# A change to a kernel

A Trainium2 kernel in raw Bass. Each change is traced through the code before it is run; then its result is given, and at the end why.

## The inputs

From the reference program:

~~~python
kernel_name = 'mk_adaln_d2_jaxref_r8_555c92'
~~~

The reference program's inputs, by name, type and shape:

~~~text
L0_attn_x: float32 [2, 1024, 128]
L0_attn_wqkv: float32 [128, 3072]
L0_attn_wo: float32 [1024, 128]
L0_ffn_w1s: float32 [128, 512]
L0_ffn_w2s: float32 [128, 512]
L0_ffn_w3s: float32 [512, 128]
L0_ffn_W1: float32 [8, 128, 512]
L0_ffn_W2: float32 [8, 128, 512]
L0_ffn_W3: float32 [8, 512, 128]
L0_ffn_Wg: float32 [128, 8]
L0_c: float32 [2, 128]
L0_wmod: float32 [128, 768]
L1_attn_wq: float32 [128, 128]
L1_attn_aq: float32 [16, 128]
L1_attn_bq: float32 [128, 16]
L1_attn_wk: float32 [128, 128]
L1_attn_ak: float32 [16, 128]
L1_attn_bk: float32 [128, 16]
L1_attn_wv: float32 [128, 128]
L1_attn_av: float32 [16, 128]
L1_attn_bv: float32 [128, 16]
L1_attn_wo: float32 [128, 128]
L1_attn_ao: float32 [16, 128]
L1_attn_bo: float32 [128, 16]
L1_ffn_gate_w: float32 [8, 128]
L1_ffn_w1: float32 [8, 128, 512]
L1_ffn_w2: float32 [8, 512, 128]
L1_c: float32 [2, 128]
L1_wmod: float32 [128, 768]
~~~

## The kernel

This version passes the check below. Parts that the changes do not touch are left out, as marked.

~~~python
from contextlib import ExitStack
import numpy as np
import concourse.bass as bass
from concourse import mybir
ALU = mybir.AluOpType
ACT = mybir.ActivationFunctionType
F32 = mybir.dt.float32
F16 = mybir.dt.float16
BF16 = mybir.dt.bfloat16
AX_X = mybir.AxisListType.X
P = 128
LAYERS = 2
B, S, D = 2, 1024, 128
TPB = S // P
NT = B * TPB
H = 16
HD0, HD1 = 64, 8
# ... lines 18 to 23 left out
A = 2 ** A_BITS
RING = 4
BANK = 512
EPS = 1e-5
MASKED = -1e30
SA, CA, GA, SB, CB, GB = range(6)
# ... lines 30 to 40 left out
        self.core = core
# ... lines 42 to 44 left out
    def sbuf(self, name, shape, dt):
        return self.enter_context(self.core.nc.sbuf_tensor(self._name(name), shape, dt))
    def psum(self, name, shape, dt=F32):
        return self.enter_context(self.core.nc.psum_tensor(self._name(name), shape, dt))
    def sem(self, name):
        handle = self.enter_context(self.core.nc.semaphore(self._name(name)))
        self.callback(lambda: self.core.nc.gpsimd.sem_clear(handle))
        return handle
# ... lines 53 to 60 left out
        self.identh = top.sbuf("identh", [P, P], F16)
        self.identb = top.sbuf("identb", [P, P], BF16)
        self.causal = top.sbuf("causal", [P, P], BF16)
        self.hT = top.sbuf("hT", [P, NT * P], F32)
# ... lines 65 to 81 left out
        buffers = norm_buffers(s)
        x_in, c_in, loaded, arriving, made, exped, silu_ready, products, step = (
            s.sem(n) for n in ("x_in", "c_in", "loaded", "arriving", "made", "exped", "silu", "products", "step"))
        block = s.block()
        @block.sync
        def _(sp):
            for layer in range(LAYERS):
                sp.dma_start(ct[:, layer], ins[f"L{layer}_cT"]).then_inc(c_in, 16)
            sp.dma_start(c.x[:], ins["L0_attn_x"].rearrange("b (t p) d -> p (b t) d", p=P)).then_inc(x_in, 16)
            for layer in range(LAYERS):
                sp.dma_start(wm[:, layer], ins[f"L{layer}_wmod"]).then_inc(loaded, 16)
            for to, source in later:
                sp.dma_start(to, source).then_inc(arriving, 16)
            sp.wait_ge(arriving, 16 * len(later))
        @block.gpsimd
        def _(pool):
            pool.memset(c.identf[:], 0.0).then_inc(made, 1)
            pool.memset(c.causal[:], 0.0).then_inc(made, 1)
            pool.wait_ge(made, 2)
            pool.affine_select(out=c.identf[:], in_=c.identf[:], compare_op=ALU.not_equal, fill=1.0, base=0,
                               pattern=[[-1, P]], channel_multiplier=1).then_inc(made, 1)
            pool.affine_select(out=c.causal[:], in_=c.causal[:], compare_op=ALU.is_ge, fill=MASKED, base=0,
                               pattern=[[-1, P]], channel_multiplier=1).then_inc(made, 1)
            pool.wait_ge(made, 4)
            pool.tensor_copy(c.identh[:], c.identf[:]).then_inc(made, 1)
            pool.tensor_copy(c.identb[:], c.identf[:]).then_inc(made, 1)
        @block.scalar
        def _(act):
            act.wait_ge(c_in, 16 * LAYERS)
            act.activation(ex[:], ct[:], ACT.Exp, scale=-1.0).then_inc(exped, 1)
# ... lines 112 to 127 left out
        def _(dve):
            dve.wait_ge(exped, 1)
            dve.tensor_scalar(ex[:], ex[:], 1.0, None, ALU.add).then_inc(step, 1)
            dve.wait_ge(step, 1)
            dve.reciprocal(ex[:], ex[:]).then_inc(step, 1)
            dve.wait_ge(step, 2)
            dve.tensor_tensor(silu[:], ex[:], ct[:], ALU.mult).then_inc(silu_ready, 1)
            dve.wait_ge(silu_ready, 1)
            dve.tensor_copy(silu_b[:], silu[:].unsqueeze(3).broadcast_to([P, LAYERS, B, P])).then_inc(silu_ready, 1)
        norm(block, buffers, c, 0, SA, CA, x_ready=(x_in, 16), ident_ready=(made, 4), mod_ready=(step, CLAMPED))
# ... lines 138 to 161 left out
def norm_modulate(core, c, layer, shift, scale, zeros=None):
    with core.scope() as s:
        buffers = norm_buffers(s)
# ... lines 165 to 170 left out
def norm(block, buffers, c, layer, shift, scale, zeros=None, x_ready=None, ident_ready=None, mod_ready=None):
# ... lines 172 to 181 left out
    def _(pool):
        pool.wait_ge(step, 2)
        pool.tensor_tensor(xc[:, halves[1], :], c.x[:, halves[1], :], bcast(mean[:, halves[1]]), ALU.subtract)\
            .then_inc(centered[1], 1)
        if zeros is not None:
            pool.memset(zeros, 0.0)
    @block.vector
    def _(dve):
        wait(dve, x_ready)
        for half in halves:
# ... lines 192 to 198 left out
        for i, half in enumerate(halves):
# ... lines 200 to 203 left out
        for i, half in enumerate(halves):
# ... lines 205 to 207 left out
            for q in range(2 * i, 2 * i + 2):
                part = slice(q * per_bank, (q + 1) * per_bank)
                dve.tensor_tensor(xc[:, part, :], xc[:, part, :], bcast(var[:, part]), ALU.mult).then_inc(xhat, 1)
    @block.scalar
    def _(act):
        for i, half in enumerate(halves):
            act.wait_ge(centered[i], 1)
            act.activation(sq[:, half, :], xc[:, half, :], ACT.Square).then_inc(squared, 1)
        for i, half in enumerate(halves):
# ... lines 217 to 219 left out
        for q in range(4):
            b = q * per_bank // TPB
            act.wait_ge(turned, q + 1)
            act.activation(c.hT[:, q * BANK:(q + 1) * BANK], xT[q][:], ACT.Identity,
                           bias=mod[:, shift, b:b + 1], scale=mod[:, scale, b:b + 1])
    @block.tensor
    def _(pe):
        wait(pe, ident_ready)
        for q in range(4):
            pe.wait_ge(xhat, q + 1)
            for k in range(per_bank):
                last = pe.transpose(xT[q][:, k * P:(k + 1) * P], xc[:, q * per_bank + k, :], c.identf[:])
            last.then_inc(turned, 1)
def project_rope(core, c, b, wqkv, rope, Qp, Kp, V):
    CH = 6
    QK = 4
    HPC = BANK // HD0
    RING = QK
    LAG = 2
    with core.scope() as s:
# ... lines 240 to 246 left out
        (h_ready, projected, rope_read, v_read, roped, hi_done, lo_done, t_done, t_read) = (
            s.sem(n) for n in ("h_ready", "projected", "rope_read", "v_read", "roped", "hi_done", "lo_done",
                               "t_done", "t_read"))
        block = s.block()
        LOOPS = TPB // 2
        @block.tensor
        def _(pe):
            def project(t, a, turns=True):
# ... lines 255 to 280 left out
        def _(dve):
            dve.sem_inc(rope_read, QK)
            dve.sem_inc(lo_done, RING)
            def low_part(t, a, ch):
                dve.wait_ge(hi_done, QK * t + ch + 1)
                dve.tensor_tensor(parts[a][:, ch, :, 1, :], turned[ch % RING][:].rearrange("p h a d -> p h (a d)"),
                                  parts[a][:, ch, :, 0, :], ALU.subtract).then_inc(lo_done, 1)
            def rotate(t, a, first=False):
                for ch in range(QK):
# ... lines 290 to 292 left out
                    src = proj[(a * CH + ch) % 4][:].rearrange("p (h d) -> p h d", h=HPC)
# ... lines 294 to 309 left out
        def _(pool):
            pool.sem_inc(roped, RING)
            with pool.Fori(0, LOOPS, 1) as it:
                for g in range(2 * QK):
                    pool.wait_ge(rope_read, 2 * QK * it + g + 1 + QK)
                    pool.wait_ge(lo_done, 2 * QK * it + g + 1)
                    for half in range(2):
                        last = pool.tensor_tensor(turned[g % RING][:, :, half, :], by_cos[g % RING][:, :, half, :],
                                                  by_sin[g % RING][:, :, 1 - half, :], ALU.add)
                    last.then_inc(roped, 1)
# ... lines 320 to 356 left out
def attend(core, c, U, Qp, Kp, V, ctxT, q_orders, k_heads):
    HW = P // U
    LOOPS = H // U // 2
    TILES = 2 * TPB
    tiles = [(a, i) for a in range(2) for i in ORDER]
    items = [(p, h) for p in range(TILES) for h in range(U)]
    N = len(items)
    width = [(i + 1) * P for _, i in tiles]
# ... lines 365 to 369 left out
    through = [U * sum(chunks[:p + 1]) // 2 for p in range(TILES)]
    INVERT, CONTEXT, COPY, NORMALISE = 2, 3, U + 3, U + 4
    with core.scope() as s:
# ... lines 373 to 386 left out
        (scored, maxed, exped, t_done, inv_made, inv_ready, inv_copied, pv_done, ctx_done) = (
            s.sem(n) for n in ("scored", "maxed", "exped", "t_done", "inv_made", "inv_ready", "inv_copied",
                               "pv_done", "ctx_done"))
        evac = [s.sem(f"evac{i}") for i in range(2)]
        block = s.block()
# ... lines 392 to 417 left out
        def _(sp):
            def load(u, a):
                heads = bass.ds(u * U, U)
# ... lines 421 to 433 left out
        def _(pe):
            def scores(it, n):
# ... lines 436 to 508 left out
        def _(act):
# ... lines 510 to 513 left out
            def exponentials(it, n):
# ... lines 515 to 518 left out
                act.activation(prob[n % 2][:, 0:width[p]], score[n % 2][:, 0:width[p]], ACT.Exp,
                               bias=negmax[:, n % 4:n % 4 + 1], accum_out=total[:, p % 4, h:h + 1])\
# ... lines 521 to 527 left out
def project_out(core, c, b, layer, units, ctxT, wo):
    HALF = S // BANK
    with core.scope() as s:
# ... lines 531 to 533 left out
        summed, gated, turned = (s.sem(n) for n in ("summed", "gated", "turned"))
        block = s.block()
        @block.tensor
        def _(pe):
            for half in range(HALF):
                for u in range(units):
                    last = pe.matmul(y_ps[half][:], wo[:, u, :], ctxT[:, u, half * BANK:(half + 1) * BANK],
                                     start=(u == 0), stop=(u == units - 1))
                last.then_inc(summed, 1)
            for half in range(HALF):
                pe.wait_ge(gated, half + 1)
                for k in range(BANK // P):
                    last = pe.transpose(yT[half][:, k * P:(k + 1) * P], y[half][:, k * P:(k + 1) * P], c.identf[:])
                last.then_inc(turned, 1)
        @block.scalar
        def _(act):
            for half in range(HALF):
                act.wait_ge(summed, half + 1)
                act.activation(y[half][:], y_ps[half][:], ACT.Copy, scale=c.mod[layer][:, GA, b:b + 1])\
                   .then_inc(gated, 1)
        @block.vector
        def _(dve):
            for half in range(HALF):
                dve.wait_ge(turned, half + 1)
                t0 = b * TPB + half * (BANK // P)
                xs = c.x[:, t0:t0 + BANK // P, :].rearrange("p t d -> p (t d)")
                dve.tensor_tensor(xs, yT[half][:], xs, ALU.add)
# ... lines 561 to 563 left out
        self.slot = s.sbuf("slot", [P, NT], mybir.dt.uint32)
# ... lines 565 to 574 left out
def route_top1(core, c, ins, r, zeros, w):
    with core.scope() as s:
# ... lines 577 to 582 left out
        before = s.sbuf("before", [P, P], F32)
        hit = s.sbuf("hit", [P, NT, NE], F32)
        mask = s.sbuf("mask", [P, NE, NT], F32)
        same = s.sbuf("same", [P, NE, NT], F32)
        upto = s.sbuf("upto", [P, NE, NT], F32)
        earlier = s.sbuf("earlier", [P, NE, NT], F32)
# ... lines 589 to 598 left out
        loaded, placed, zeroed, scored, step, ranked, turned = (
            s.sem(n) for n in ("loaded", "placed", "zeroed", "scored", "step", "ranked", "turned"))
        block = s.block()
        @block.sync
        def _(sp):
            sp.dma_start(wg[:], ins["L0_ffn_Wg"]).then_inc(loaded, 16)
            for t0 in range(0, SLOT_TILES, NE):
                sp.dma_start(r.x_sorted[t0 * P:(t0 + NE) * P, :].rearrange("(t p) d -> p t d", p=P),
                             zeros[:, 0:NE, :]).then_inc(zeroed, 16)
            sp.dma_start(w.up[:], ins["L0_ffn_w1s"]).then_inc(zeroed, 16)
            sp.dma_start(w.up2[:], ins["L0_ffn_w2s"]).then_inc(zeroed, 16)
            sp.dma_start(w.down[:], ins["L0_ffn_w3s"].rearrange("(f p) d -> p f d", p=P)).then_inc(zeroed, 16)
            sp.wait_ge(zeroed, 16 * (SLOT_TILES // NE + 3))
# ... lines 612 to 638 left out
        def _(act):
            act.wait_ge(turned, 1)
            for q in range(4):
                act.copy(r.h[:, 4 * q:4 * q + 4, :].rearrange("p t d -> p (t d)"), hx[q][:])
# ... lines 643 to 692 left out
def finish_tokens(dve, c, r, step, sent, q, shared):
    part = slice(4 * q, 4 * q + 4)
# ... lines 695 to 717 left out
        block = s.block()
# ... lines 719 to 832 left out
def shared_expert(core, c, w, first, acc, meanwhile, finish=None):
    CHUNKS = NT * P // BANK // 2
    TPC = BANK // P
    with core.scope() as s:
# ... lines 837 to 841 left out
        upped, gelued, multiplied, y_ready, taken = (
            s.sem(n) for n in ("upped", "gelued", "multiplied", "y_ready", "taken"))
        sent = [s.gpsimd_dma_sem(f"sent{q}") for q in range(4)]
        block = s.block()
        @block.gpsimd
        def _(pool):
            meanwhile(pool, sent)
# ... lines 849 to 871 left out
        def _(act):
            for k in range(CHUNKS * FC):
                act.wait_ge(upped, 2 * k + 1)
                if k >= 2:
                    act.wait_ge(multiplied, k - 1)
                act.activation(gelu[k % 2][:], u_ps[k % 2][:], ACT.Gelu).then_inc(gelued, 1)
        @block.vector
        def _(dve):
            for ch in range(CHUNKS):
                for f in range(FC):
                    k = ch * FC + f
                    dve.wait_ge(gelued, k + 1)
                    dve.wait_ge(upped, 2 * k + 2)
                    dve.tensor_tensor(hidden[ch][:, f, :], u2_ps[f % 2][:], gelu[f % 2][:], ALU.mult).then_inc(multiplied, 1)
            if finish is not None:
                for q in range(first):
                    finish(dve, taken, sent, q, acc[:, q * TPC:(q + 1) * TPC, :])
            for ch in range(CHUNKS):
                dve.wait_ge(y_ready, ch + 1)
                if finish is not None:
                    finish(dve, taken, sent, first + ch, y_ps[ch][:])
# ... lines 893 to 902 stand in the diff
def norm_and_weights(core, c, ins, w):
    RANK = 16
    with core.scope() as s:
        a_qkv = s.sbuf("a_qkv", [RANK, 3, D], F32)
        b_qkv = s.sbuf("b_qkv", [RANK, 3, D], F32)
        a_o = s.sbuf("a_o", [RANK, D], F32)
        b_o = s.sbuf("b_o", [RANK, D], F32)
        w_qkv = s.sbuf("w_qkv", [P, 3, D], F32)
# ... lines 911 to 925 stand in the diff
                sp.dma_start(buffer[:], ins["lora_" + name]).then_inc(loaded, 16)
            sp.dma_start(a_o[:].rearrange("k (g r d) -> k g r d", g=4, r=4),
                         ins["lora_a_o"].rearrange("k g (r z) -> k g r z", r=4)[:, :, :, 0:HD1]).then_inc(loaded, 16)
            padded = ins["lora_w_o"].rearrange("(r z) g d -> g r z d", r=4)
            for g in range(4):
                sp.dma_start(w_o[32 * g:32 * g + 32, :], padded[g, :, 0:HD1, :]).then_inc(loaded, 16)
        @block.tensor
        def _(pe):
            pe.wait_ge(loaded, 16 * LOADS)
            for j in range(3):
                pe.matmul(low_qkv[:, j, :], a_qkv[:, j, :], b_qkv[:, j, :], start=True, stop=True)
            pe.matmul(low_o[:], a_o[:], b_o[:], start=True, stop=True).then_inc(product, 1)
        @block.vector
        def _(dve):
            dve.wait_ge(loaded, 16 * LOADS)
            dve.wait_ge(product, 1)
            dve.scalar_tensor_tensor(out=w_qkv[:, 0:2], in0=low_qkv[:, 0:2], scalar=1.0 / RANK, in1=w_qkv[:, 0:2],
                                     op0=ALU.mult, op1=ALU.add)
            dve.scalar_tensor_tensor(out=w.wv[:], in0=low_qkv[:, 2], scalar=1.0 / RANK, in1=w_qkv[:, 2],
                                     op0=ALU.mult, op1=ALU.add)
            dve.scalar_tensor_tensor(out=w_o[:], in0=low_o[:], scalar=1.0 / RANK, in1=w_o[:],
# ... lines 947 to 955 stand in the diff
    GROUPS = B * 4
    HALF = 4
    E_STEPS = [(0, j) for j in range(4)] + [(1, j) for j in range(8)]
    M_STEPS = [("diagonal", 0), (3, 0), (2, 0), (1, 0), ("diagonal", 1), (7, 1), (6, 1), (5, 1),
               (4, 0), (5, 0), (6, 0), (7, 0)]
    STEPS = len(E_STEPS)
    N = GROUPS * STEPS
    OFF = STEPS + 4
# ... lines 964 to 973 stand in the diff
    def halves_before(e):
        return 2 * (e // STEPS) + (e % STEPS > 3)
    def columns(e):
        half, j = E_STEPS[e % STEPS]
        first = max(j - HALF * half, 0) * P
        return half, j, first, BANK - first
    def diagonal(e):
        half, j = E_STEPS[e % STEPS]
# ... lines 982 to 998 stand in the diff
        PT = [s.sbuf(f"PT{i}", [P, 4, BANK], F32) for i in range(RINGS)]
        parts = [s.sbuf(f"parts{i}", [P, 2, 2, TPB, 3], F32) for i in range(2)]
        low = s.sbuf("low", [P, 2, 2 * TPB], F32)
        low_parts = [s.sbuf(f"low_parts{i}", [P, 2, 2, 2 * TPB], F16) for i in range(2)]
        shift = [s.sbuf(f"shift{i}", [8 * TPB, P], F16) for i in range(2)]
        ctx = [s.sbuf(f"ctx{i}", [P, BANK], F32) for i in range(2)]
        inv = [s.sbuf(f"inv{i}", [P, HALF, 4], F32) for i in range(2)]
        ctxn = s.sbuf("ctxn", [P, NT, D], F32)
        ctxT = s.sbuf("ctxT", [P, BANK], F32)
# ... lines 1008 to 1046 stand in the diff
                    block_ = PT[e % RINGS][:, :, 0:P]
                    pool.affine_select(out=block_, in_=block_, compare_op=ALU.is_ge, fill=0.0, base=0,
# ... lines 1049 to 1071 stand in the diff
                if jobs >= 2:
# ... lines 1073 to 1085 stand in the diff
                                  c.causal[:].unsqueeze(1).broadcast_to([P, HALF, P]), start=True, stop=False)
                    for k in range(HALF):
                        t = (part * HALF + k) * P
                        for a in range(2):
                            rows = slice(ROWS * a, ROWS * (a + 1))
                            last = pe.matmul(out[:, a, k * P:(k + 1) * P], w.QT[rows, 2 * G + p, t:t + P],
                                             w.KT[rows, 2 * G + p, t:t + P], start=False, stop=(k == HALF - 1))
                else:
                    k0, k1 = part * BANK, min(kind * P, (part + 1) * BANK)
                    for a in range(2):
                        rows = slice(ROWS * a, ROWS * (a + 1))
                        t = kind * P
# ... lines 1098 to 1120 stand in the diff
                pe.matmul(out[0:8 * TPB, 0, 0:P], low_parts[G % 2][:].rearrange("p a s t -> p (a s t)"), c.identh[:],
                          start=True, stop=True).then_inc(filled, 1)
            def turn_context(n):
                out = slot()
                pe.wait_ge(ctx_read, n + 1)
                for k in range(HALF):
                    last = pe.transpose(out[:, 0, k * P:(k + 1) * P], ctx[n % 2][:, k * P:(k + 1) * P], c.identf[:])
                last.then_inc(filled, 1)
            def turn_normed(n):
                out = slot()
                b, half = n // 8, n % 2
                pe.wait_ge(taken, taken_by["normed", n])
                for k in range(HALF):
                    last = pe.transpose(out[:, 0, k * P:(k + 1) * P], ctxn[:, b * TPB + half * HALF + k, :], c.identf[:])
                last.then_inc(filled, 1)
            def output(n):
                out = slot()
                b, half = n // 8, n % 2
                pe.wait_ge(taken, taken_by["turned", n])
# ... lines 1140 to 1142 left out
                last.then_inc(filled, 1)
            def products(e):
                b, g = divmod(e // STEPS, 4)
                half, j, first, width = columns(e)
                pe.wait_ge(exped, 4 * (e + 1))
                if diagonal(e):
                    pe.wait_ge(selected, diagonals_until(e))
                if j == 0 and halves_before(e) > 0:
                    pe.wait_ge(ctx_read, halves_before(e))
                for r in range(4):
                    last = pe.matmul(pv[32 * r:32 * r + 32, first:BANK], V[:, b * TPB + j, 4 * g + r, :],
                                     PT[e % RINGS][:, r, 0:width], start=(j == 0), stop=(j == HALF * half + 3))
# ... lines 1155 to 1168 stand in the diff
                    turn_normed(halves_before(e - CTX))
                if last_of_half(e - OUT) and (e - OUT) // STEPS % 4 == 3:
# ... lines 1171 to 1191 stand in the diff
                    if e >= RINGS:
                        act.wait_ge(pv_done, e - RINGS + 1)
                    for r in range(4):
                        n = 4 * e + r
                        act.wait_ge(scored, n + 1)
                        act.activation(PT[e % RINGS][:, r, 0:width], st[n % RINGS][:, 0:width], ACT.Exp)\
                           .then_inc(exped, 1)
                if last_of_half(e - PV_LAG):
                    n = halves_before(e - PV_LAG)
                    act.wait_ge(pv_done, e - PV_LAG + 1)
                    if n >= 2:
                        act.wait_ge(taken, taken_by["normed", n - 2])
                    act.copy(ctx[n % 2][:], pv[:]).then_inc(ctx_read, 1)
        @block.vector
# ... lines 1206 to 1222 stand in the diff
                    dve.wait_ge(maxed, 2)
                if u % STEPS == 0 and p == 0 and G >= 2:
                    dve.wait_ge(lowest, G - 1)
                heads = parts[G % 2][:, :, p]
                src = slot()
                if kind == "diagonal":
                    dve.tensor_reduce(heads[:, :, HALF * part:HALF * (part + 1), 0],
                                      src[:].rearrange("p a (t k) -> p a t k", t=HALF), AX_X, ALU.max,
                                      negate=True).then_inc(taken, 1)
                else:
                    width = min(kind * P - part * BANK, BANK)
                    dve.tensor_reduce(heads[:, :, kind, 1 + part], src[:, :, 0:width], AX_X, ALU.max,
                                      negate=True).then_inc(taken, 1)
            def combine(G):
                dve.wait_ge(taken, jobs)
                if G >= 1:
                    dve.wait_ge(low_lo, G)
                if G >= 2:
                    dve.wait_ge(filled, taken_by["lowest", G - 2])
                dve.tensor_reduce(low[:], parts[G % 2][:].rearrange("p a q t k -> p a (q t) k"), AX_X, ALU.min)\
                   .then_inc(lowest, 1)
                dve.wait_ge(lowest, G + 1)
                hi, lo = low_parts[G % 2][:, :, 0, :], low_parts[G % 2][:, :, 1, :]
                dve.tensor_scalar(hi, low[:], 1.0 / BIG, None, ALU.mult).then_inc(low_hi, 1)
                dve.wait_ge(low_hi, G + 1)
                dve.scalar_tensor_tensor(out=lo, in0=low[:], scalar=1.0 / BIG, in1=hi, op0=ALU.mult,
                                         op1=ALU.subtract).then_inc(low_lo, 1)
            def take_shift(G):
                src = slot()
                if G >= 2:
                    dve.wait_ge(shifted, 16 * SHIFT_DMAS * (G - 1))
                dve.tensor_copy(shift[G % 2][:], src[0:8 * TPB, 0, 0:P]).then_inc(taken, 1)
            def normalise(n):
                b, g, half = n // 8, n // 2 % 4, n % 2
                src = slot()[:, 0, :].rearrange("p (t r d) -> p t r d", t=HALF, r=4)
                if n >= 2:
                    dve.wait_ge(taken, taken_by["normed", n - 2])
                dve.reciprocal(inv[n % 2][:], src[:, :, :, HD1]).then_inc(inverted, 1)
                dve.wait_ge(inverted, n + 1)
                t0 = b * TPB + half * HALF
                dve.tensor_tensor(ctxn[:, t0:t0 + HALF, 32 * g:32 * g + 32].rearrange("p t (r d) -> p t r d", r=4),
                                  src[:, :, :, 0:HD1], inv[n % 2][:].unsqueeze(3).broadcast_to([P, HALF, 4, HD1]),
                                  ALU.mult).then_inc(taken, 1)
            def take_turned(n):
                src = slot()
                dve.tensor_copy(ctxT[:], src[:, 0, :]).then_inc(taken, 1)
            def add_output(n):
                b, half = n // 8, n % 2
                src = slot()
                t0 = b * TPB + half * HALF
                xs = c.x[:, t0:t0 + HALF, :].rearrange("p t d -> p (t d)")
                dve.tensor_tensor(xs, src[:, 0, :], xs, ALU.add).then_inc(taken, 1)
# ... lines 1275 to 1292 stand in the diff
        nc = core.nc
        self.rows = nc.dram_tensor("rows", [NT * P, D + NE], F32).ap()
        self.w_up = [s.sbuf(f"w_up{i}", [P, FF], F32) for i in range(RING)]
        self.w_down = [s.sbuf(f"w_down{i}", [P, FC, D], F32) for i in range(RING)]
        self.staged = [s.sem(f"staged{i}") for i in range(RING)]
        self.slots = nc.dram_tensor("slots", [B, NE, TOPK], mybir.dt.uint32).ap()
def route_experts_choice(core, c, ins, r, out):
    UNROLL = 3
    with core.scope() as s:
# ... lines 1302 to 1304 left out
        same, earlier, own = tables[:, 0:P], tables[:, P:2 * P], tables[:, 2 * P:]
# ... lines 1306 to 1308 left out
        row = s.sbuf("row", [P, NT, D + NE], F32)
# ... lines 1310 to 1324 left out
        slot, high, low = (s.sbuf(n, [P, NT * NE], I32) for n in ("slot", "high", "low"))
        hot_high, hot_low = (s.sbuf(n, [P, NT, NE, A], F16) for n in ("hot_high", "hot_low"))
        spread = s.sbuf("spread", [P, B, NE, A], F32)
# ... lines 1328 to 1334 left out
        loaded, tabled, scored, exped, step, counted, totaled, turned, rowed, stored, listed, hot, linked = (
            s.sem(n) for n in ("loaded", "tabled", "scored", "exped", "step", "counted", "totaled", "turned",
                               "rowed", "stored", "listed", "hot", "linked"))
        block = s.block()
# ... lines 1339 to 1389 left out
        def _(act):
            act.wait_ge(step, 2)
            act.activation(prob[:], prob[:], ACT.Exp).then_inc(exped, 1)
            for q in range(4):
                act.wait_ge(scored, q + 2)
                act.copy(row[:, 4 * q:4 * q + 4, 0:D], hx[q][:].rearrange("p (t d) -> p t d", d=D)).then_inc(rowed, 1)
            act.wait_ge(step, 5)
            act.copy(row[:, :, D:D + NE], prob[:]).then_inc(rowed, 1)
        @block.gpsimd
        def _(pool):
            pool.wait_ge(tabled, 64)
            pool.wait_ge(step, 10)
            numbered = hot_low[:].rearrange("p t e a -> p t (e a)")
            pool.tensor_tensor(numbered, numbered, ids[:].unsqueeze(2).broadcast_to([P, NT, NE * A]), ALU.mult)\
                .then_inc(hot, 1)
        @block.vector
        def _(dve):
# ... lines 1407 to 1443 left out
            value = best[:]
# ... lines 1445 to 1486 left out
def chosen_experts(core, c, ins, r, out):
    LOOPS = NE // RING
    TILES = B * 2
    out_rows = out.rearrange("b s d -> (b s) d")
    with core.scope() as s:
        rows = [s.sbuf(f"rows{i}", [P, TILES, D + NE], F32) for i in range(RING)]
# ... lines 1493 to 1503 left out
        block = s.block()
        @block.sync
        def _(sp):
            with sp.Fori(0, LOOPS - 1, 1) as it:
                for k in range(RING):
                    sp.wait_ge(y_ready, RING * it + k + 1)
                    load_expert(sp, ins, r, RING * (it + 1) + k, k)
        @block.gpsimd
        def _(pool):
            def index(e, i):
                return bass.IndirectOffsetOnAxis(ap=r.token[:, i // 2, e, i % 2:i % 2 + 1], axis=0)
# ... lines 1515 to 1574 left out
        def _(act):
            act.sem_inc(gelued, FC)
            with act.Fori(0, LOOPS, 1) as it:
                for k in range(RING):
                    e = RING * it + k
                    for f in range(FC):
                        act.wait_ge(upped, FC * e + f + 1)
                        act.activation(hidden[k % 2][:, f, :], u_ps[f][:], ACT.Gelu).then_inc(gelued, 1)
# ... lines 1583 to 1610 left out
def block0(core, c, ins):
    with core.scope() as s:
        Qp = s.sbuf("Qp", [P, H, S], F16)
        Kp = s.sbuf("Kp", [P, H, S], F16)
        V = s.sbuf("V", [P, TPB, H * HD0], F32)
# ... lines 1616 to 1629 left out
        norm_modulate(core, c, 0, SB, CB, zeros=acc[:])
# ... lines 1631 to 1651 left out
    core = Core(nc)
# ... lines 1653 to 1657 left out
    half = HD0 // 2
# ... lines 1659 to 1665 left out
def choice_tables():
    part = np.arange(P)
    tile, expert = part // NE, part % NE
    same = (tile[:, None] // TPB == tile // TPB) & (expert[:, None] == expert)
    earlier = same & (tile[:, None] < tile)
# ... lines 1671 to 1708 left out
~~~

## The check

Each version is built for the chip and then run in the instruction-level simulator with its race detector on. The run must end, and the outputs must be finite and agree with the reference within bounds. A version can fail by a data race, a semaphore race, a deadlock, NaN or inf, wrong values, a read of memory that it has not written, or a refusal by the build. The simulator fills memory that was never written with NaN and refuses most reads of bytes that still belong to an earlier tile. The race detector takes semaphore waits and drains, with what follows from them, as order. Queue order serves between TensorE's matmuls and transposes, except in the row-tile case below; on another engine it does not order a compute instruction's write after an earlier compute instruction's read, whatever the distance. It also counts as data races, when nothing orders them, two engines on one PSUM bank and 32-partition quadrant, reads included; two matmuls from different row tiles of one tiling mode into one bank and quadrant; and two Pool instructions in which different Q7 cores both read or both write the same 16 partitions, the cores being counted from each operand's start partition. A wait on an engine's compute instruction covers its earlier compute instructions. Most reads of SBUF or PSUM bytes last written under another tensor's name are refused, padding included.

## Change 1, to the kernel above

~~~diff
--- before.py
+++ after.py
@@ -893,10 +893,14 @@
                 else:
                     dve.tensor_copy(acc[:, (first + ch) * TPC:(first + ch + 1) * TPC, :], y_ps[ch][:])
 BIG = 2.0 ** 14
+ROWS = 64
+SHIFT_ROW = 32
 class Narrow:
     def __init__(self, s):
         self.QT = s.sbuf("QT", [P, B * H // 2, S], F16)
         self.KT = s.sbuf("KT", [P, B * H // 2, S], F16)
+        self.spread = s.sbuf("spread", [P, 2, 2, 4, P], F16)
+        self.big = s.sbuf("big", [P, 1], F32)
         self.wqk = s.sbuf("wqk", [P, 2, D], F32)
         self.wv = s.sbuf("wv", [P, D], F32)
         self.wo = s.sbuf("wo", [P, B, D], F32)
@@ -911,15 +915,31 @@
         w_o = s.sbuf("w_o", [P, D], F32)
         low_qkv = s.psum("low_qkv", [P, 3, D])
         low_o = s.psum("low_o", [P, D])
-        loaded, product, summed = s.sem("loaded"), s.sem("product"), s.sem("summed")
+        loaded, product, summed, cleared = (s.sem(n) for n in ("loaded", "product", "summed", "cleared"))
         buffers = norm_buffers(s)
         block = s.block()
-        norm(block, buffers, c, 1, SA, CA)
         LOADS = 5 + 4
         @block.gpsimd
         def _(pool):
-            pool.memset(w.QT[:].bitcast(F32), 0.0)
-            pool.memset(w.KT[:].bitcast(F32), float(np.array([BIG, BIG], np.float16).view(np.float32)[0]))
+            pool.memset(w.spread[:].rearrange("p j i q k -> p (j i q k)").bitcast(F32), 0.0).then_inc(cleared, 1)
+            pool.memset(w.big[:], 0.0).then_inc(cleared, 1)
+            pool.wait_ge(cleared, 2)
+            pool.memset(w.big[SHIFT_ROW:ROWS], BIG).then_inc(cleared, 1)
+            pool.wait_ge(cleared, 3)
+            pool.memset(w.big[ROWS + SHIFT_ROW:P], BIG).then_inc(cleared, 1)
+            pool.wait_ge(cleared, 4)
+        @block.scalar
+        def _(act):
+            act.wait_ge(cleared, 1)
+            for part in range(2):
+                for pair in range(4):
+                    rows = c.identh[:].rearrange("r (a q d p) -> r a q d p", a=2, q=2, p=4)[:, :, 0, :, pair]\
+                                      .unsqueeze(2).broadcast_to([P, 2, 2, HD1])
+                    to = w.spread[:, 0, part, pair].rearrange("r (a s i d) -> r a s i d", a=2, i=2, d=HD1)
+                    act.copy(to[:, :, 0:2, part, :], rows)
+                    to = w.spread[:, 1, part, pair].rearrange("r (a i s d) -> r a i s d", a=2, s=2, d=HD1)
+                    act.copy(to[:, :, part, :, :], rows)
+        norm(block, buffers, c, 1, SA, CA)
         @block.sync
         def _(sp):
             for buffer, name in ((a_qkv, "a_qkv"), (b_qkv, "b_qkv"), (b_o, "b_o"), (w_qkv, "w_qkv")):
@@ -947,9 +967,10 @@
                                      op0=ALU.mult, op1=ALU.add).then_inc(summed, 1)
             dve.wait_ge(summed, 1)
             for which, scale in ((0, float(HD1) ** -0.5), (1, 1.0)):
-                dve.tensor_scalar(w.wqk[:, which].rearrange("k (a d p) -> k p a d", a=2, p=H // 2),
-                                  w_qkv[:, which].rearrange("k (p a d) -> k p a d", a=2, p=H // 2),
-                                  scale, None, ALU.mult)
+                for q in range(2):
+                    dve.tensor_scalar(w.wqk[:, which].rearrange("k (a q d p) -> k q p a d", a=2, q=2, p=4)[:, q],
+                                      w_qkv[:, which].rearrange("k (q p a d) -> k q p a d", a=2, q=2, p=4)[:, q],
+                                      scale, None, ALU.mult)
             for b in range(B):
                 dve.tensor_tensor(w.wo[:, b, :], w_o[:], c.gate_a[:, b, :], ALU.mult)
 def attend_narrow(core, c, w):
@@ -964,10 +985,9 @@
     PV_LAG, TURN, NORM, CTX, OUT = 2, STEPS, 4, 6, 8
     TOTAL = N + OFF + OUT + 1
     RINGS = 3
-    ROWS = 64
-    SHIFT_ROW = 32
     SLOT_PARTS = ((0, 1, 0, 1), (0, 0, 1, 1))
-    ROW_DMAS = 2 * 4
+    ROW_DMAS = 2 * 2 * 4
+    WARM = 4
     SHIFT_DMAS = 2
     def last_of_half(e):
         return 0 <= e < N and e % STEPS in (3, STEPS - 1)
@@ -982,17 +1002,20 @@
         return j >= HALF * half
     def diagonals_until(e):
         return sum(diagonal(k) for k in range(e + 1))
-    taken_by, jobs_so_far = {}, 0
+    taken_by, jobs_so_far = {}, WARM
     for u in range(TOTAL):
         e = u - OFF
-        jobs_so_far += 2 * (u < N)
-        for name, n, here in (("lowest", (u - TURN) // STEPS, u >= TURN and (u - TURN) % STEPS == 0 and u - TURN < N),
-                              ("normed", halves_before(e - NORM), last_of_half(e - NORM)),
+        jobs_so_far += u < N
+        for name, n, here in (("normed", halves_before(e - NORM), last_of_half(e - NORM)),
                               ("turned", halves_before(e - CTX), last_of_half(e - CTX) and (e - CTX) // STEPS % 4 == 3),
                               ("output", halves_before(e - OUT), last_of_half(e - OUT) and (e - OUT) // STEPS % 4 == 3)):
             if here:
                 jobs_so_far += 1
                 taken_by[name, n] = jobs_so_far
+        jobs_so_far += u < N
+        if u >= TURN and (u - TURN) % STEPS == 0 and u - TURN < N:
+            jobs_so_far += 1
+            taken_by["lowest", (u - TURN) // STEPS] = jobs_so_far
     with core.scope() as s:
         split = s.sbuf("split", [P, 2, 2, B * S], F16)
         V = s.sbuf("V", [P, NT, H, 32], F32)
@@ -1008,39 +1031,63 @@
         mx = [s.psum(f"mx{i}", [P, 2, BANK]) for i in range(2)]
         st = [s.psum(f"st{i}", [P, BANK]) for i in range(RINGS)]
         pv = s.psum("pv", [P, BANK])
-        (projected, hi_done, lo_done, v_copied, cleared, ones_set, filled, taken, maxed, lowest, low_hi, low_lo,
+        (projected, hi_done, lo_done, moved, cleared, bordered, filled, taken, maxed, lowest, low_hi, low_lo,
          shifted, scored, exped, selected, pv_done, ctx_read, inverted) = (
-            s.sem(n) for n in ("projected", "hi_done", "lo_done", "v_copied", "cleared", "ones_set", "filled",
+            s.sem(n) for n in ("projected", "hi_done", "lo_done", "moved", "cleared", "bordered", "filled",
                                "taken", "maxed", "lowest", "low_hi", "low_lo", "shifted", "scored", "exped",
                                "selected", "pv_done", "ctx_read", "inverted"))
-        q_in, k_in = ([s.sem(f"{n}{b}") for b in range(B)] for n in ("q_in", "k_in"))
+        rows_in = [[s.sem(f"rows_in{b}{q}") for q in range(2)] for b in range(B)]
         block = s.block()
-        PROJ = [(b, half, which) for b in range(B) for half in range(2) for which in range(2)]
-        def load_rows(eng, b, which, T, arrived):
+        PROJ = [(b, half, which) for b in range(B) for half in range(2) for which in (1, 0)]
+        MOVES = [(1, half, pair) for half in range(2) for pair in range(2)] + \
+                [(which, half, pair) for pair in (2, 3) for half in range(2) for which in (1, 0)]
+        JOBS = [("project", n) for n in range(4)] + [("move", n) for n in range(len(MOVES))] + \
+               [("values", n) for n in range(4)] + [("project", n) for n in range(4, 8)]
+        FIRST_JOBS = 8
+        def moves_until(n):
+            return sum(kind != "project" for kind, _ in JOBS[:n + 1])
+        def wait_bank(eng, n):
+            kind, k = JOBS[n - RINGS]
+            eng.wait_ge(lo_done, k + 1) if kind == "project" else eng.wait_ge(moved, moves_until(n - RINGS))
+        def load_rows(sp, b, q):
             tokens = slice(b * S, (b + 1) * S)
+            for which, T in ((1, w.KT), (0, w.QT)):
+                for a in range(2):
+                    for slot, part in enumerate(SLOT_PARTS[which]):
+                        row, r = ROWS * a + HD1 * slot, ROWS * a + 32 * q
+                        pair = b * (H // 2) + 4 * q
+                        sp.dma_start(T[row:row + HD1, pair:pair + 4, :], split[r:r + 32, part, which, tokens])\
+                          .then_inc(rows_in[b][q], 16)
+        def load_shift(sp, G):
+            sp.wait_ge(taken, taken_by["lowest", G])
             for a in range(2):
-                for slot, part in enumerate(SLOT_PARTS[which]):
-                    row = ROWS * a + HD1 * slot
-                    eng.dma_start(T[row:row + HD1, b * (H // 2):(b + 1) * (H // 2), :], split[ROWS * a:ROWS * (a + 1), part, which, tokens])\
-                       .then_inc(arrived[b], 16)
+                row = ROWS * a + SHIFT_ROW
+                sp.dma_start(w.QT[row:row + 2, 2 * G:2 * G + 2, :],
+                             shift[G % 2][4 * TPB * a:4 * TPB * (a + 1), :]).then_inc(shifted, 16)
         @block.sync
         def _(sp):
             sp.wait_ge(lo_done, 4)
-            load_rows(sp, 0, 0, w.QT, q_in)
+            load_rows(sp, 0, 1)
+            load_shift(sp, 0)
             sp.wait_ge(lo_done, 8)
-            load_rows(sp, 1, 0, w.QT, q_in)
-            load_rows(sp, 1, 1, w.KT, k_in)
-            for G in range(GROUPS):
-                sp.wait_ge(taken, taken_by["lowest", G])
-                for a in range(2):
-                    row = ROWS * a + SHIFT_ROW
-                    sp.dma_start(w.QT[row:row + 2, 2 * G:2 * G + 2, :],
-                                 shift[G % 2][4 * TPB * a:4 * TPB * (a + 1), :]).then_inc(shifted, 16)
+            load_rows(sp, 1, 0)
+            load_shift(sp, 1)
+            load_rows(sp, 1, 1)
+            for G in range(2, GROUPS):
+                load_shift(sp, G)
         @block.gpsimd
         def _(pool):
             pool.memset(V[:], 0.0).then_inc(cleared, 1)
             pool.wait_ge(cleared, 1)
-            pool.memset(V[:, :, :, HD1:HD1 + 1], 1.0).then_inc(ones_set, 1)
+            pool.memset(V[:, :, :, HD1:HD1 + 1], 1.0).then_inc(cleared, 1)
+            pool.wait_ge(cleared, 2)
+            n = 0
+            for T, value in ((w.QT, 0.0), (w.KT, float(np.array([BIG, BIG], np.float16).view(np.float32)[0]))):
+                for a in range(2):
+                    rows = slice(ROWS * a + SHIFT_ROW, ROWS * (a + 1))
+                    pool.memset(T[rows, 4:].rearrange("p q k -> p (q k)").bitcast(F32), value).then_inc(bordered, 1)
+                    n += 1
+                    pool.wait_ge(bordered, n)
             for e in range(N):
                 if diagonal(e):
                     pool.wait_ge(exped, 4 * (e + 1))
@@ -1049,23 +1096,32 @@
                                        pattern=[[0, 4], [1, P]], channel_multiplier=-1).then_inc(selected, 1)
         @block.tensor
         def _(pe):
-            for n, (b, half, which) in enumerate(PROJ):
+            def job(n):
+                kind, k = JOBS[n]
                 if n >= RINGS:
-                    pe.wait_ge(lo_done, n - RINGS + 1)
-                t0 = b * S + half * BANK
-                pe.matmul(st[n % RINGS][:], w.wqk[:, which, :], c.hT[:, t0:t0 + BANK], start=True, stop=True)\
-                  .then_inc(projected, 1)
-            for q in range(4):
-                n = len(PROJ) + q
-                if q < RINGS:
-                    pe.wait_ge(lo_done, n - RINGS + 1)
+                    wait_bank(pe, n)
+                out = st[n % RINGS]
+                if kind == "project":
+                    b, half, which = PROJ[k]
+                    t0 = b * S + half * BANK
+                    last = pe.matmul(out[:], w.wqk[:, which, :], c.hT[:, t0:t0 + BANK], start=True, stop=True)
+                elif kind == "move":
+                    which, half, pair = MOVES[k]
+                    pe.wait_ge(lo_done, 2 * half + 2 - which)
+                    last = move(out[:], which, half, pair)
                 else:
-                    pe.wait_ge(v_copied, q - RINGS + 1)
-                for k in range(4):
-                    t = 4 * q + k
-                    last = pe.matmul(st[n % RINGS][:, k * P:(k + 1) * P], c.hT[:, t * P:(t + 1) * P], w.wv[:],
-                                     start=True, stop=True)
+                    if k == 0:
+                        pe.wait_ge(cleared, 2)
+                    for t in range(4):
+                        last = pe.matmul(out[:, t * P:(t + 1) * P], c.hT[:, (4 * k + t) * P:(4 * k + t + 1) * P], w.wv[:],
+                                         start=True, stop=True)
                 last.then_inc(projected, 1)
+            def move(out, which, half, pair):
+                for part in range(2):
+                    last = pe.matmul(out, w.spread[:, which, part, pair, :],
+                                     split[:, part, which, half * BANK:(half + 1) * BANK],
+                                     start=(part == 0), stop=(part == 1))
+                return last
             jobs = 0
             def slot():
                 nonlocal jobs
@@ -1073,13 +1129,25 @@
                     pe.wait_ge(taken, jobs - 1)
                 jobs += 1
                 return mx[(jobs - 1) % 2]
+            for n in range(FIRST_JOBS):
+                job(n)
+                if n in (5, 7):
+                    for pair in range(2):
+                        out = slot()
+                        pe.wait_ge(lo_done, n - 3)
+                        move(out[:, 0, :], 0, (n - 5) // 2, pair).then_inc(filled, 1)
             def maxima(u, p):
                 G, (kind, part) = u // STEPS, M_STEPS[u % STEPS]
                 b, g = divmod(G, 4)
                 out = slot()
-                if u % STEPS == 0 and p == 0 and g == 0:
-                    pe.wait_ge(q_in[b], 16 * ROW_DMAS)
-                    pe.wait_ge(k_in[b], 16 * ROW_DMAS)
+                if p == 0 and G == 0 and u in (0, 4):
+                    pe.wait_ge(moved, 2 if u == 0 else 4)
+                    pe.wait_ge(taken, 2 if u == 0 else 4)
+                if p == 0 and G == 1 and u % STEPS == 0:
+                    pe.wait_ge(moved, len(MOVES))
+                if p == 0 and G >= 2 and u % (2 * STEPS) == 0:
+                    pe.wait_ge(rows_in[b][g // 2], 16 * ROW_DMAS)
+                    pe.wait_ge(bordered, 4)
                 if kind == "diagonal":
                     for a in range(2):
                         pe.matmul(out[:, a, :].rearrange("p (t k) -> p t k", t=HALF), c.identb[:],
@@ -1098,23 +1166,23 @@
                         last = pe.matmul(out[:, a, 0:k1 - k0], w.QT[rows, 2 * G + p, t:t + P],
                                          w.KT[rows, 2 * G + p, k0:k1], start=True, stop=True)
                 last.then_inc(filled, 1)
-            def scores(e, p):
+            def scores(e, heads):
                 G = e // STEPS
                 half, j, first, width = columns(e)
-                if e % STEPS == 0 and p == 0:
+                if e % STEPS == 0 and heads[0] == 0:
                     pe.wait_ge(shifted, 16 * SHIFT_DMAS * (G + 1))
-                if e == 0 and p == 0:
-                    pe.wait_ge(ones_set, 1)
-                    pe.wait_ge(v_copied, 4)
-                n = 4 * e + 2 * p
-                if n > 0:
-                    pe.wait_ge(exped, n - 1)
+                n = 4 * e + heads[-1]
+                if n >= RINGS:
+                    pe.wait_ge(exped, n - RINGS + 1)
+                else:
+                    pe.wait_ge(lo_done, len(PROJ))
                 q0 = half * BANK + first
                 k0 = j * P
-                for a in range(2):
-                    rows = slice(ROWS * a, ROWS * (a + 1))
-                    pe.matmul(st[(n + a) % RINGS][:, 0:width], w.KT[rows, 2 * G + p, k0:k0 + P],
-                              w.QT[rows, 2 * G + p, q0:q0 + width], start=True, stop=True).then_inc(scored, 1)
+                for h in heads:
+                    rows = slice(ROWS * (h % 2), ROWS * (h % 2 + 1))
+                    pair = 2 * G + h // 2
+                    pe.matmul(st[(4 * e + h) % RINGS][:, 0:width], w.KT[rows, pair, k0:k0 + P],
+                              w.QT[rows, pair, q0:q0 + width], start=True, stop=True).then_inc(scored, 1)
             def turn_lowest(G):
                 out = slot()
                 pe.wait_ge(low_lo, G + 1)
@@ -1155,14 +1223,14 @@
                 last.then_inc(pv_done, 1)
             for u in range(TOTAL):
                 e = u - OFF
+                if FIRST_JOBS + u < len(JOBS):
+                    job(FIRST_JOBS + u)
+                if 0 <= e < N:
+                    scores(e, (0, 1))
                 if u < N:
-                    for p in range(2):
-                        maxima(u, p)
+                    maxima(u, 0)
                 if 0 <= e < N:
-                    for p in range(2):
-                        scores(e, p)
-                if u >= TURN and (u - TURN) % STEPS == 0 and (u - TURN) // STEPS < GROUPS:
-                    turn_lowest((u - TURN) // STEPS)
+                    scores(e, (2,))
                 if last_of_half(e - NORM):
                     turn_context(halves_before(e - NORM))
                 if last_of_half(e - CTX) and (e - CTX) // STEPS % 4 == 3:
@@ -1171,21 +1239,31 @@
                     output(halves_before(e - OUT))
                 if 0 <= e - PV_LAG < N:
                     products(e - PV_LAG)
+                if 0 <= e < N:
+                    scores(e, (3,))
+                if u < N:
+                    maxima(u, 1)
+                if u >= TURN and (u - TURN) % STEPS == 0 and u - TURN < N:
+                    turn_lowest((u - TURN) // STEPS)
         @block.scalar
         def _(act):
-            for n, (b, half, which) in enumerate(PROJ):
+            for n, (kind, k) in enumerate(JOBS):
                 act.wait_ge(projected, n + 1)
-                t0 = b * S + half * BANK
-                act.copy(split[:, 0, which, t0:t0 + BANK], st[n % RINGS][:]).then_inc(hi_done, 1)
-                if n == 3:
-                    act.wait_ge(lo_done, 4)
-                    load_rows(act, 0, 1, w.KT, k_in)
-            act.wait_ge(ones_set, 1)
-            for q in range(4):
-                n = len(PROJ) + q
-                act.wait_ge(projected, n + 1)
-                act.copy(V[:, 4 * q:4 * q + 4, :, 0:HD1],
-                         st[n % RINGS][:].rearrange("p (t h d) -> p t h d", t=4, h=H)).then_inc(v_copied, 1)
+                src = st[n % RINGS]
+                if kind == "project":
+                    b, half, which = PROJ[k]
+                    t0 = b * S + half * BANK
+                    act.copy(split[:, 0, which, t0:t0 + BANK], src[:]).then_inc(hi_done, 1)
+                elif kind == "move":
+                    which, half, pair = MOVES[k]
+                    to = (w.QT, w.KT)[which][:, pair, half * BANK:(half + 1) * BANK]
+                    if which == 1:
+                        act.activation(to, src[:], ACT.Identity, bias=w.big[:]).then_inc(moved, 1)
+                    else:
+                        act.copy(to, src[:]).then_inc(moved, 1)
+                else:
+                    act.copy(V[:, 4 * k:4 * k + 4, :, 0:HD1],
+                             src[:].rearrange("p (t h d) -> p t h d", t=4, h=H)).then_inc(moved, 1)
             for e in range(N + PV_LAG):
                 if e < N:
                     half, j, first, width = columns(e)
@@ -1206,17 +1284,24 @@
         def _(dve):
             for i in range(2):
                 dve.memset(parts[i][:], 3e38).then_inc(maxed, 1)
-            for n, (b, half, which) in enumerate(PROJ):
-                dve.wait_ge(hi_done, n + 1)
+            def low_part(k):
+                b, half, which = PROJ[k]
+                n = JOBS.index(("project", k))
+                dve.wait_ge(hi_done, k + 1)
                 t0 = b * S + half * BANK
                 dve.tensor_tensor(split[:, 1, which, t0:t0 + BANK], st[n % RINGS][:],
                                   split[:, 0, which, t0:t0 + BANK], ALU.subtract).then_inc(lo_done, 1)
+            for k in range(4):
+                low_part(k)
             jobs = 0
             def slot():
                 nonlocal jobs
                 dve.wait_ge(filled, jobs + 1)
                 jobs += 1
                 return mx[(jobs - 1) % 2]
+            for n in range(WARM):
+                half, pair = divmod(n, 2)
+                dve.tensor_copy(w.QT[:, pair, half * BANK:(half + 1) * BANK], slot()[:, 0, :]).then_inc(taken, 1)
             def maxima(u, p):
                 G, (kind, part) = u // STEPS, M_STEPS[u % STEPS]
                 if u == 0 and p == 0:
@@ -1275,18 +1360,21 @@
             for u in range(TOTAL):
                 e = u - OFF
                 if u < N:
-                    for p in range(2):
-                        maxima(u, p)
-                if u >= TURN and (u - TURN) % STEPS == 0 and (u - TURN) // STEPS < GROUPS:
-                    take_shift((u - TURN) // STEPS)
+                    maxima(u, 0)
                 if last_of_half(e - NORM):
                     normalise(halves_before(e - NORM))
                 if last_of_half(e - CTX) and (e - CTX) // STEPS % 4 == 3:
                     take_turned(halves_before(e - CTX))
                 if last_of_half(e - OUT) and (e - OUT) // STEPS % 4 == 3:
                     add_output(halves_before(e - OUT))
+                if u < N:
+                    maxima(u, 1)
+                if u >= TURN and (u - TURN) % STEPS == 0 and u - TURN < N:
+                    take_shift((u - TURN) // STEPS)
                 if u < N and u % STEPS == STEPS - 1:
                     combine(u // STEPS)
+                if FIRST_JOBS + u < len(JOBS) and JOBS[FIRST_JOBS + u][0] == "project":
+                    low_part(JOBS[FIRST_JOBS + u][1])
 class Choice:
     def __init__(self, core, s):
         self.token = s.sbuf("token", [P, B, NE, 2], mybir.dt.uint32)
~~~

### Trace

1. Hunks in order.
 - Globals `ROWS`, `SHIFT_ROW` move up; `Narrow` gains `spread` [P,2,2,4,P] fp16 (4096 B per partition) and `big` [P,1].
 - `norm_and_weights`: semaphore `cleared`; Pool fills `spread` and `big` instead of QT/KT; ACT copies `identh` into `spread`; `norm` is called after them.
 - `wqk` column order becomes (a q d p).
 - `ROW_DMAS` 16, `WARM` 4; `taken_by` renumbered.
 - Semaphores `moved`, `bordered`, `rows_in[b][q]`; lists `PROJ`, `MOVES`, `JOBS`; `load_rows`, `load_shift`; SP and Pool bodies.
 - PE: `job`, `move`, warm moves into mx, new waits in `maxima`; `scores` by head list; new loop order.
 - ACT: loop over JOBS. DVE: `low_part`, warm copies, new loop order.

2. Pool in `norm_and_weights`. `spread` as F32 is 1024 words; `big` is cleared, then rows 32:64 and 96:128 get 16384. Do overlapping writes by different Q7 cores race? Between the clear and the first sub-range stands `pool.wait_ge(cleared, 2)`, then waits for 3 and 4. The Trainium skill's GPSIMD page says consecutive Pool instructions are no barrier between Q7 cores; these waits are completion waits, so the order holds, including before `norm`'s Pool work.

3. ACT copies into `spread`. `act.wait_ge(cleared, 1)` follows the first Pool increment, which is the `spread` memset. Source: identh columns 64a + 0 + 4d + pair, shape [P,2,1,8] broadcast to [P,2,2,8]. Q destination: column 64a + 16s + 8·part + d, s = 0,1. K destination: 64a + 16·part + 8s + d. Slots of 8 rows: Q gets hi,lo,hi,lo and K gets hi,hi,lo,lo, equal to `SLOT_PARTS = ((0, 1, 0, 1), (0, 0, 1, 1))`. Each (which, part, pair) block is written once, so no two copies overlap. Columns 32..63 of each half stay zero. `identh` was written in an earlier block.

4. `wqk`. Destination column 64a+32q+4d+p holds source (q p a d), so head pair 4q+p, side a, dimension d. The views are [128,4,2,8] on both sides. A move with q = 0 selects pairs 0..3. DMA source rows 64a+32q .. +32 are ordered d then p, and the destination [8,4,1024] is d then p. They agree. Per (b,q) there are 2·2·4 = 16 DMAs, which equals `ROW_DMAS`.

5. Who writes every byte of QT and KT? K pairs 0,1 come from MOVES 0..3, Q pairs 0,1 from the four warm copies, pairs 2,3 from MOVES 4..11. All cover 128 rows and both halves. K adds `bias=w.big[:]`, so rows 32..63 hold 16384; Q rows there are 0. Pairs 4..15: rows 64a+0..31 by DMA, rows 64a+32..63 by Pool memset of 12·1024 fp16 = 6144 F32 words. Nothing is left unwritten.

6. PE first jobs, st bank n % 3. Jobs 0..3 are projects K0,Q0,K1,Q1. Job 3 waits lo_done 1; job 4 (move K half 0 pair 0) waits lo_done 2 for its bank and 1 for its data; job 5 lo_done 3; job 6 lo_done 4 and data `2*1+2-1` = 3; job 7 waits moved 1. Warm moves after n = 5 wait lo_done 2 (Q half 0), after n = 7 wait 4 (Q half 1). Warm slots 2 and 3 wait taken 1 and 2. DVE runs four `low_part` calls, then drains the warm slots in the order (0,0),(0,1),(1,0),(1,1), as PE fills them. ACT reads a project bank first, and DVE waits `hi_done`, so the two readers never share a bank in time. No cycle.

7. Later jobs. u = 0..7 run the moves 8..15, u = 8..11 the values, u = 12..15 projects 4..7. Job 16 waits moves_until(13) = 10. Job 23 at u = 15 waits lo_done 5, which DVE gives at the end of u = 12. That needs hi_done 5 from ACT, whose queue has by then only earlier jobs. `JOBS.index(("project", 4))` is 20, bank 2, the same bank PE used. Closed.

8. `maxima` operands. u = 0: moved 2 and taken 2 give K and Q half 0 of pairs 0,1; steps 0..3 use only tokens below 512. u = 4: moved 4, taken 4. u = 12 (G = 1): moved 12 gives pairs 2,3. u = 24, 48, 72: rows_in[0][1], [1][0], [1][1] at 256, each a full count on its own semaphore, plus bordered 4. The DMA page of the Trainium skill says only the full count means all data landed; these waits take it.

9. Slot numbering. PE per u: maxima 0, context, normed, output, maxima 1, lowest. DVE: maxima 0, normalise, take_turned, add_output, maxima 1, take_shift. `taken_by` adds 1, the three kinds, 1, then lowest, starting from 4. At u = 12 lowest 0 is 4 + 26 + 1 = 31 on all sides. DVE's `jobs` also counts the four warm slots, so combine's `dve.wait_ge(taken, jobs)` is reachable.

10. SP order: does `load_shift(0)` before `wait_ge(lo_done, 8)` block anything? It waits for taken at u = 12, which needs only jobs and maxima through u = 12. PE reaches scores at u = 16, needs shifted 32, and SP has issued that. rows_in[1][0] goes out after lo_done 8 (u = 15), needed at u = 48; rows_in[1][1] after load_shift(1) (u = 24), needed at u = 72. Shift writes into QT rows 32,33 follow taken of lowest, hence follow the maxima reads and every move or border memset of those pairs. Could increments of shift 1 satisfy the wait for 32? PE waits for it at u = 16, before turn_lowest(1) at u = 24, on which load_shift(1) depends.

11. `scores`. Heads (0,1): n = 4e+1, wait exped 4e-1, which frees the banks of 4e-3 and 4e-2. Head 2 waits 4e, head 3 waits 4e+1. At e = 0, n = 1 and 2 wait lo_done 8, so the banks of jobs 21..23 are read out; n = 3 waits exped 1. For e = 3, ACT waits pv_done 1, given by products(0) in PE's trip e = 2. For e = N-1 = 95, ACT needs pv_done 93 from products(92), in trip e = 94, before scores(95). Head 3 of e follows products(e-2), which needs exped 4(e-1), already due. ACT's context copy after its trip e needs products(e-2), issued in the same PE trip before head 3. No cycle.

12. V after the removed `ones_set` and `v_copied` waits. Pool clears V and sets the ones with waits 1 and 2. PE waits `cleared, 2` before the first values job, ACT's copy waits that job's projected, so ACT's write follows the memsets. Products wait exped, an ACT instruction later than the four V copies; a wait on an engine's compute instruction covers its earlier compute instructions. The ones column is covered by PE's own wait.

13. PSUM and legality: mx 4 banks, st 3, pv 1, as before. `move` writes 512 fp32 into one bank with start on part 0 and stop on part 1; the PSUM page allows one bank per output, and each group is finished before the bank is reused. Pool touches SBUF only. DVE and ACT read PSUM as F32 and write fp16 to SBUF.

14. Weighing. No unordered access, shared increment, cycle or unwritten byte was found. The riskiest new access is the read of V by `products` with its explicit waits gone, closed by `pe.wait_ge(exped, 4 * (e + 1))` together with `pe.wait_ge(cleared, 2)`. Next is PE's read of the moved QT/KT, closed by the moved and taken waits at u = 0, 4 and 12. The forecast is that the version passes.

Verdict before the run: it passes the check (chance of passing: 87 in 100).

### Result

The version passed the check. It also gave the right result on a Trainium2 chip.

## Why change 1 passed

A near version failed with a data race:

~~~text
RaceCondition: Serialization hazard (Pool instruction with Q7 core 0 writing SBUF partitions 96-111 then Pool instruction with Q7 core 6 writing SBUF partitions 96-111): the earlier instruction is Pool instruction #184 and engine Pool is only synchronized with Pool instructions through #183 when the current instruction issues; two Q7 cores both reading, or both writing, the same 16 SBUF partitions at the same time can corrupt data and hang the Pool engine (seen on trn2 hardware). Make the Pool engine wait for the earlier instruction's completion before it issues the current one.
Earlier instruction:
[cut]
~~~

From that version to this one:

~~~diff
--- before.py
+++ after.py
@@ -927,5 +927,6 @@
             pool.memset(w.big[SHIFT_ROW:ROWS], BIG).then_inc(cleared, 1)
             pool.wait_ge(cleared, 3)
-            pool.memset(w.big[ROWS + SHIFT_ROW:P], BIG)
+            pool.memset(w.big[ROWS + SHIFT_ROW:P], BIG).then_inc(cleared, 1)
+            pool.wait_ge(cleared, 4)
         @block.scalar
         def _(act):
~~~

The place most easily broken is the hand-over from the last `big` memset to `norm`'s Pool work. `pool.memset(w.big[ROWS + SHIFT_ROW:P], BIG)` starts at partition 96, so Q7 core 0 writes partitions 96-111. The next Pool compute instruction in queue order is `norm`'s `pool.tensor_tensor(xc[:, halves[1], :], ...)`. It starts at partition 0, so core 6 writes 96-111.

`norm` puts only `pool.wait_ge(step, 2)` before that instruction. No printed line makes any `step` increment follow the memset, so it does not order the pair.

The near version had neither `.then_inc(cleared, 1)` on that memset nor `pool.wait_ge(cleared, 4)`. Its message gives "Q7 core 0 writing SBUF partitions 96-111 then ... Q7 core 6", with Pool synchronized only through #183 when #184 is the earlier one. That fits the wait for 3 being the last wait on Pool's own work. The printed part of the message names no tensors, so the second instruction is likely `norm`'s subtraction.

The deciding rule is the message's: Pool must wait for the earlier instruction's completion. The skill's GPSIMD page agrees that consecutive Pool instructions are no barrier between cores. The hazard is real on trn2. The passing version ran right on a chip; the near version on a chip: not run.

The trace in hindsight. The forecast was right. Step 2 decided it: it carried the completion waits "for 3 and 4" through "before `norm`'s Pool work", exactly the pair the near version left open, though it did not count the cores (0 against 6).

One false phrase: step 13, "write fp16 to SBUF". `V` is declared `F32` and ACT copies into it; `parts` is F32 too. This is harmless.

Recounted and agreeing: 24 jobs, 12 moves, lowest 0 at 4 + 26 + 1 = 31, 16 row DMAs giving 256, pv_done 93 for trip 95, 8 PSUM banks. Step 14 named the read of V as riskiest; the pass reports nothing there. The pass also settles, for the simulator, the doubts over cycles in steps 6, 7, 10 and 11.

To carry over. When a change adds Pool instructions that start at a partition other than 0, count each operand's Q7 cores from its start and check that Pool waits on their completion before its next instruction on those partitions, including the first one of a helper called afterwards.
